# A change to a kernel

A Trainium2 kernel in raw Bass. Each change is traced through the code before it is run; then its result is given, and at the end why.

## The inputs

From the reference program:

~~~python
kernel_name = 'mk_early_fusion_d1_tok_img768_r4_4321bd'
~~~

The reference program's inputs, by name, type and shape:

~~~text
x: float32 [4, 3, 64, 64]
txt: float32 [4, 128, 192]
L0_tok_conv_w: float32 [192, 3, 4, 4]
L0_tok_conv_b: float32 [192]
L0_tok_k_w: float32 [96, 192]
L0_tok_k_b: float32 [96]
L0_tok_v_w: float32 [96, 192]
L0_tok_v_b: float32 [96]
L0_tok_q_w: float32 [96, 192]
L0_tok_q_b: float32 [96]
L0_tok_proj_w: float32 [192, 96]
L0_tok_proj_b: float32 [192]
L0_attn_Wqkv: float32 [192, 576]
L0_attn_bqkv: float32 [576]
L0_attn_Wb1: float32 [192, 128]
L0_attn_Wb2: float32 [128, 60]
L0_attn_temperature: float32 [1]
L0_attn_Wproj: float32 [192, 192]
L0_attn_bproj: float32 [192]
L0_attn_ln_w: float32 [192]
L0_attn_ln_b: float32 [192]
L0_attn_mn_w: float32 [16]
L0_attn_mn_b: float32 [16]
L0_ffn_router_w: float32 [8, 192]
L0_ffn_w1: float32 [8, 512, 192]
L0_ffn_w2: float32 [8, 192, 512]
~~~

## The kernel

This version passes the check below. Parts that the changes do not touch are left out, as marked.

~~~python
from contextlib import ExitStack
from math import log, prod
import concourse.bass as bass
from concourse import mybir
ALU = mybir.AluOpType
ACT = mybir.ActivationFunctionType
F32 = mybir.dt.float32
F16 = mybir.dt.float16
I32 = mybir.dt.int32
U32 = mybir.dt.uint32
AX_X = mybir.AxisListType.X
P = 128
B = 4
NI = 256
D = 192
DC = D // 2
KD = 96
NP1 = 3 * 4 * 4 + 1
CT = 3
T = B * CT
IT = NI // P
H = 12
DH = D // H
# ... lines 24 to 30 left out
R = 128
E = 8
# ... lines 33 to 40 left out
WIN = STEP + LAG
WINDOWS = [0] + list(range(LEAD - LAG, NS - LAG, STEP))
# ... lines 43 to 48 stand in the diff
W2L = W2H + MC * D
# ... lines 50 to 58 left out
def build(nc, A, x2_dram, y_dram, out):
    with ExitStack() as ctx:
        def sb(name, shape, dt=F32):
            return ctx.enter_context(nc.sbuf_tensor(name, shape, dt))
        def sem(name):
            return ctx.enter_context(nc.semaphore(name))
        bank = [ctx.enter_context(nc.psum_tensor(f"bank{i}", [P, 512], F32)) for i in range(8)]
        def parts_of(name, *shapes):
            sizes = [prod(s[1:]) for s in shapes]
            whole = places.setdefault(name, sb(name, [P, max_words[name]]) if name not in places else None)
            views, at_ = [], 0
            for shape, n in zip(shapes, sizes):
                view = whole[0:shape[0], at_:at_ + n]
                names = "abc"[:len(shape) - 1]
                if len(names) > 1:
                    view = view.rearrange("p (" + " ".join(names) + ") -> p " + " ".join(names), **dict(zip(names, shape[1:])))
                views.append(view)
                at_ += n
            assert at_ <= max_words[name]
            return views
# ... lines 79 to 84 left out
        bias_half = bias_half.bitcast(F16).rearrange("p (v n) -> p v n", v=2)
        bq, pr = parts_of("second_place", (1, 3 * D), (P, T, 4 * H))
        (x2,) = parts_of("second_place", (P, 2, CT * D))
# ... lines 88 to 98 stand in the diff
        ident16 = sb("ident16", [P, P], F16)
        causal = sb("causal", [P, P])
        before = sb("before", [P, P])
        ones = sb("ones", [P, P])
# ... lines 103 to 109 left out
        cwb = sb("cwb", [DC, 2, NP1])
        unit = sb("unit", [1, NP1])
# ... lines 112 to 118 stand in the diff
        vs = early[:, 4 * IT * NI:4 * IT * NI + B * IT * D].rearrange("p (t d) -> p t d", d=D)
        nmax = sb("nmax", [P, B * IT])
# ... lines 121 to 132 stand in the diff
        temp = sb("temp", [P, 1])
        htemp = sb("htemp", [P, 1])
        stat = sb("stat", [P, T, 6])
        mv = sb("mv", [P, T, 2])
        nwt = sb("nwt", [P, 6, CT * H])
# ... lines 138 to 142 left out
        ga = sb("ga", [P, T, 2 * H])
        gb = sb("gb", [P, T, 2 * H])
# ... lines 145 to 150 stand in the diff
        st_half = sb("st_half", [P, 2, 2, G * HG * VE], F16)
        den_sq = sb("den_sq", [P, 2, CT * H])
        den_eps = sb("den_eps", [P, 1])
        vmean = sb("vmean", [P, 2, H])
# ... lines 155 to 161 stand in the diff
        iota_p = sb("iota_p", [P, P])
        iota_p16 = sb("iota_p16", [P, P], F16)
        row1 = sb("row1", [P, 1])
        choice1 = sb("choice1", [P, 2 * T])
        sel = sb("sel", [P, 2, T, E])
# ... lines 167 to 209 left out
        s_lnb_mm = sem("lnb_mm")
# ... lines 211 to 216 stand in the diff
        s_g_mm = sem("g_mm")
# ... lines 218 to 238 left out
        s_vb_mm = sem("vb_mm")
# ... lines 240 to 259 left out
        s_t0_full = sem("t0_full")
        s_t0_free = sem("t0_free")
        s_t1_full = sem("t1_full")
        s_t1_free = sem("t1_free")
        s_at_mm = sem("at_mm")
        s_mask_done = sem("mask_done")
# ... lines 266 to 268 left out
        s_state32 = sem("state32")
# ... lines 270 to 273 left out
        s_o_ready = sem("o_ready")
        s_var_ready = sem("var_ready")
        s_ohat_ready = sem("ohat_ready")
        s_x2_ready = sem("x2_ready")
# ... lines 278 to 287 stand in the diff
        s_w_loaded = [sem(f"w_loaded{i}") for i in range(2 * T // CT)]
# ... lines 289 to 291 left out
        s_ls_ready = sem("ls_ready")
        s_ex_ready = sem("ex_ready")
        s_pb_ready = sem("pb_ready")
        s_sel_ready = sem("sel_ready")
# ... lines 296 to 320 left out
        s_first_added = sem("first_added")
# ... lines 322 to 339 stand in the diff
            ne = STG // width
            es = slice(0, ne) if half is None else slice(half * ne // 2, (half + 1) * ne // 2)
# ... lines 342 to 355 left out
        def _(sp):
# ... lines 357 to 359 left out
            def weights(n):
                kind, e0 = jobs[n]
                width = parts[kind][0]
# ... lines 363 to 368 left out
                    sp.dma_start(staging[n][:, 0:cols], w).then_inc(s_w_loaded[n], 16)
# ... lines 370 to 377 stand in the diff
                weights(n)
            sp.wait_ge(s_wqhigh_ready, 2)
            sp.wait_ge(s_biaslow_ready, 1)
            for v in range(2):
                sp.dma_start(w_half[D - P + v:D - P + v + 1, 1, 1, 0:3 * D], bias_half[:, v, :]).then_inc(s_bias_placed, 16)
# ... lines 383 to 403 left out
        def _(pool):
            step = [0]
            def link(ins):
                step[0] += 1
                ins.then_inc(s_pool_step, 1)
                pool.wait_ge(s_pool_step, step[0])
# ... lines 410 to 456 left out
            def rows_low(b):
                pool.wait_ge(s_xhi_ready, 2 * (b + 1))
                xrow, xf = xr[:, b % 2 * CT:(b % 2 + 1) * CT, :], x2[:, b % 2, :, :]
                pool.tensor_tensor(xrow[:, :, P:2 * P], xf[:, :, 0:P], xrow[:, :, 0:P], ALU.subtract).then_inc(s_xlo_ready, 1)
                pool.tensor_tensor(xrow[:, :, P + D:2 * D], xf[:, :, P:D], xrow[:, :, 2 * P:P + D], ALU.subtract).then_inc(s_xlo_ready, 1)
            pool.wait_ge(s_gated, 1)
            pool.wait_ge(s_vg_ready, 1)
            for t in range(1, T):
                if t < B:
                    pool.wait_ge(s_mask_done, 4 * t + 1)
                    gated_values(t)
# ... lines 468 to 476 stand in the diff
                if i >= 4:
# ... lines 478 to 502 left out
        def _(pe):
# ... lines 504 to 565 left out
                values(i)
# ... lines 567 to 580 stand in the diff
            himg(1)
            scores(3)
            prob_t(2)
# ... lines 584 to 589 stand in the diff
# ... lines 590 to 596 left out
            def projected(out_, t, c0, c1):
                x_, w = xT[:, t % 2], w_half[:, :, :, c0:c1]
                pe.matmul(out_, x_[:, 0], w[:, 0, 0], start=True, stop=False)
                pe.matmul(out_, x_[:, 1], w[:, 0, 0], start=False, stop=False)
                pe.matmul(out_, x_[:, 0], w[:, 1, 0], start=False, stop=False)
                pe.matmul(out_, x_[:, 2], w[:, 0, 1], start=False, stop=False)
                return pe.matmul(out_, x_[0:D - P + 2, 3], w[0:D - P + 2, 1, 1], start=False, stop=True)
            def queries_keys(t):
# ... lines 605 to 613 left out
                projected(bank[2 + t % 2][:, 0:2 * D], t, 0, 2 * D).then_inc(s_qk_mm, 1)
            def values_hidden(t):
# ... lines 616 to 622 stand in the diff
                    pe.wait_ge(s_gT_ready, t)
                pe.transpose(bank[6][:, 0:P], g1[:, t % 2, :], ident[:]).then_inc(s_gT_mm, 1)
            def params(t):
# ... lines 626 to 631 stand in the diff
# ... lines 632 to 640 left out
            def take(u):
                pe.wait_ge(s_t0_free, u)
                pe.wait_ge(s_t1_free, u)
# ... lines 644 to 710 left out
            def outputs_t(t):
# ... lines 712 to 714 left out
                pe.wait_ge(s_ohat_ready, b + 1)
# ... lines 716 to 718 left out
                mm.then_inc(s_t0_full, 1)
            def project(t):
# ... lines 721 to 745 stand in the diff
            state_step(0)
            for t in range(T + 1):
# ... lines 748 to 753 left out
                if 0 <= t - 4 < PT:
# ... lines 755 to 801 stand in the diff
            pe.matmul(bank[0][:, 0:T * E], before[:], mv_, start=True, stop=True)
            pe.matmul(bank[0][:, T * E:2 * T * E], ones[:], mv_, start=True, stop=True).then_inc(s_rank_mm, 1)
# ... lines 804 to 883 left out
        def _(act):
            def weights_high(n):
# ... lines 886 to 891 stand in the diff
                act.wait_ge(s_g_mm, i + 1)
                act.activation(gsb[:, i * 512:(i + 1) * 512], bank[7][0:NP1, :], ACT.Copy).then_inc(s_g_ready, 1)
# ... lines 894 to 908 left out
            def himg(b):
                act.wait_ge(s_himg_mm, b + 1)
                act.wait_ge(s_rinv_ready, b + 1)
                for n in range(IT):
                    i = b * IT + n
                    act.activation(h[:, b * CT + n, :], bank[5 + b % 2][:, n * D:(n + 1) * D], ACT.Copy, scale=rinv[:, i:i + 1]).then_inc(s_himg_ready, 1)
# ... lines 915 to 917 left out
            for b in range(B):
                himg(b)
# ... lines 920 to 929 stand in the diff
                    act.wait_ge(s_xT_mm, t - 1)
                act.activation(xs[:, t % 2, 0:P], xn[:, t % 2, 0:P], ACT.Copy).then_inc(s_xhigh_ready, 1)
                act.activation(xs[:, t % 2, 2 * P:P + D], xn[:, t % 2, P:D], ACT.Copy).then_inc(s_xhigh_ready, 1)
# ... lines 933 to 985 left out
            def rows_high(b):
                act.wait_ge(s_x2_ready, (b + 1) * CT)
                if b >= 2:
                    act.wait_ge(s_x2_stored[b % 2], 16)
                xrow, xf = xr[:, b % 2 * CT:(b % 2 + 1) * CT, :], x2[:, b % 2, :, :]
                act.activation(xrow[:, :, 0:P], xf[:, :, 0:P], ACT.Copy).then_inc(s_xhi_ready, 1)
                act.activation(xrow[:, :, 2 * P:P + D], xf[:, :, P:D], ACT.Copy).then_inc(s_xhi_ready, 1)
# ... lines 993 to 1001 left out
            for t in range(T + 1):
# ... lines 1003 to 1016 left out
                if 0 <= t - 4 < PT:
                    u = use["o", t - 4]
                    act.wait_ge(s_t0_full, u + 1)
                    act.activation(oT[0:DC, u % 2, :, :].rearrange("p c n -> p (c n)"), bank[0][0:DC, 0:2 * P], ACT.Copy).then_inc(s_t0_free, 1)
                if t in high_at:
# ... lines 1022 to 1055 stand in the diff
                    act.wait_ge(s_low_ready, i - 1)
# ... lines 1057 to 1079 left out
        def _(dve):
            step = [0]
            def link(ins):
                step[0] += 1
                ins.then_inc(s_step, 1)
                dve.wait_ge(s_step, step[0])
            def after(ins):
                step[0] += 1
                ins.then_inc(s_step, 1)
                return step[0]
            def rsqrt_steps(y, a, w):
                sq = nwt[:, 5, 0:w]
                yi = y.bitcast(I32)
                n = after(dve.tensor_scalar(yi, a.bitcast(I32), 1, None, ALU.logical_shift_right))
                yield
                dve.wait_ge(s_step, n)
                n = after(dve.tensor_scalar(yi, yi, -1.0, RSQRT_MAGIC, ALU.mult, ALU.add))
                for _ in range(3):
                    yield
                    dve.wait_ge(s_step, n)
                    n = after(dve.tensor_tensor(sq, y, y, ALU.mult))
                    yield
                    dve.wait_ge(s_step, n)
                    n = after(dve.scalar_tensor_tensor(out=sq, in0=sq, scalar=-0.5, in1=a, op0=ALU.mult, op1=ALU.mult))
                    yield
                    dve.wait_ge(s_step, n)
                    n = after(dve.scalar_tensor_tensor(out=y, in0=sq, scalar=1.5, in1=y, op0=ALU.add, op1=ALU.mult))
# ... lines 1107 to 1113 stand in the diff
            link(dve.memset(vg[:, :, 1, DH:VE], 0.0))
# ... lines 1115 to 1119 left out
            def weights_low(n, halves=(0, 1)):
                dve.wait_ge(s_w_high, n + 1)
                for half in halves:
                    w, high, low = staged(n, half)
                    ins = dve.scalar_tensor_tensor(out=low, in0=w, scalar=WS, in1=high, op0=ALU.mult, op1=ALU.subtract)
                if half == 1:
                    ins.then_inc(s_w_low, 1)
# ... lines 1127 to 1139 left out
            def biases():
# ... lines 1141 to 1147 stand in the diff
                for w, scale in ((slice(0, 2 * D), FS), (slice(2 * D, 3 * D), VS)):
                    n = after(dve.tensor_scalar(bq[:, w], bq[:, w], scale, None, ALU.mult))
# ... lines 1150 to 1161 stand in the diff
                link(dve.bn_stats(stat[:, t, :], src))
                link(dve.bn_aggr(mv[:, t, :], stat[:, t, :]))
            def two_norms(t0, t1):
                n = t1 - t0
                a, r = nwt[:, 0, 0:2 * n], nwt[:, 1, 0:2 * n]
                link(dve.tensor_scalar(a[:, 0:n], mv[:, t0:t1, 1], EPS, None, ALU.add))
                link(dve.scalar_tensor_tensor(out=a[:, n:2 * n], in0=a[:, 0:n], scalar=EPS, in1=mv[:, t0:t1, 1], op0=ALU.mult, op1=ALU.add))
# ... lines 1169 to 1174 stand in the diff
            def prob_t(b):
# ... lines 1176 to 1225 left out
            for t in range(T):
# ... lines 1227 to 1232 left out
                dve.scalar_tensor_tensor(out=eb[:, t % 2, :], in0=bank[2 + t % 2][:, 0:2 * D], scalar=0.0,
# ... lines 1234 to 1239 stand in the diff
                                         op0=ALU.add, op1=ALU.mult).then_inc(s_g1_ready, 1)
# ... lines 1241 to 1244 left out
            dve.tensor_tensor(gc[:], gb[:, :, 0:H], gb[:, :, H:2 * H], ALU.subtract).then_inc(s_dph_ready, 1)
# ... lines 1246 to 1252 left out
            dve.tensor_tensor(gc[:], gc[:], ga[:, :, 0:H], ALU.mult).then_inc(s_cos_ready, 1)
            dve.wait_ge(s_gate_tanh, 2)
            link(dve.tensor_scalar(gate1[:], gate1[:], 0.5, 1.5, ALU.mult, ALU.add))
            first = slice(0, CT * H)
            dve.tensor_tensor(v32[:, first, :], v32[:, first, :], gate1[:].rearrange("p t h -> p (t h)")[:, first].unsqueeze(2).broadcast_to([P, CT * H, DH]),
# ... lines 1258 to 1271 stand in the diff
                                      ALU.mult, ALU.add).then_inc(s_x2_ready, 1)
            def head_var(t):
# ... lines 1274 to 1301 stand in the diff
                    if t:
                        dve.wait_ge(s_atlow_ready, 4 * t)
                    for n in range(4):
                        i, g0 = n // 2, n % 2 * GB
                        dve.tensor_tensor(atm[:, i, g0:g0 + GB, :], bank[2 + n][:, 0:GB * P].rearrange("p (g l) -> p g l", g=GB),
                                          causal[:].unsqueeze(1).broadcast_to([P, GB, P]), ALU.mult).then_inc(s_mask_done, 1)
# ... lines 1308 to 1311 left out
                    if c < 2:
# ... lines 1313 to 1316 left out
                        dve.tensor_tensor(state[:], bank[7][:, 0:H * VE],
# ... lines 1318 to 1335 stand in the diff
                    for n in range(4):
                        i, g0 = n // 2, n % 2 * GB
                        dve.wait_ge(s_athigh_ready, 4 * t + n + 1)
                        dve.tensor_tensor(at_half[:, 1, i, g0:g0 + GB, :], atm[:, i, g0:g0 + GB, :], at_half[:, 0, i, g0:g0 + GB, :],
                                          ALU.subtract).then_inc(s_atlow_ready, 1)
                        go_on(chain)
                    if c < 2:
                        dve.wait_ge(s_sthigh_ready, 2 * b + c + 1)
                        dve.tensor_tensor(st_half[:, t % 2, 1, :], state[:], st_half[:, t % 2, 0, :], ALU.subtract).then_inc(s_state_ready, 1)
# ... lines 1345 to 1397 stand in the diff
            link(dve.tensor_tensor_scan(flat(inc), flat(keep), flat(tot), 0.0, ALU.mult, ALU.add))
            n_tiles = after(dve.tensor_scalar(cnti[:], inc[:, :, T - 1], float(P - 1), None, ALU.add))
            n_before = after(dve.tensor_tensor(tot, inc, tot, ALU.subtract))
            dve.wait_ge(s_step, n_tiles)
            n_tiles = after(dve.tensor_scalar(cnti[:], cnti[:], 7, None, ALU.logical_shift_right))
            dve.wait_ge(s_step, n_before)
# ... lines 1404 to 1436 left out
            for n, i in enumerate(WINDOWS):
                ins = dve.tensor_tensor(packf[:, n, :], expf[:, i:i + WIN], pow8[:], ALU.mult)
# ... lines 1439 to 1504 left out
            for b in SUM_ORDER:
                ts = range(b * CT, (b + 1) * CT)
# ... lines 1507 to 1518 left out
def kernel(**inputs):
# ... lines 1520 to 1529 left out
    wb2 = a["L0_attn_Wb2"].reshape(R, H, 5)
    lay = {
# ... lines 1532 to 1545 left out
        "mnw": np.tile(a["L0_attn_mn_w"], DC // DH)[:, None],
        "mnb": np.tile(a["L0_attn_mn_b"], DC // DH)[:, None],
# ... lines 1548 to 1563 left out
~~~

## The check

Each version is built for the chip and then run in the instruction-level simulator with its race detector on. The run must end, and the outputs must be finite and agree with the reference within bounds. A version can fail by a data race, a semaphore race, a deadlock, NaN or inf, wrong values, a read of memory that it has not written, or a refusal by the build. The simulator fills memory that was never written with NaN and refuses most reads of bytes that still belong to an earlier tile.

## Change 1, to the kernel above

~~~diff
--- before.py
+++ after.py
@@ -43,6 +43,7 @@
 assert WIN * 3 < 32 and LEAD <= WIN
 NTOK = T * P
 WS = 256.0
+RS = 64.0
 W1H, W1L = 0, FI
 W1BH, W1BL = 2 * FI, 3 * FI
 W2H = 4 * FI
@@ -88,11 +89,10 @@
         x2 = x2.rearrange("p b (c d) -> p b c d", d=D)
         xn, eb, th, g1, g1T, xs = parts_of("third_place", (P, 2, D), (P, 2, 2 * D), (P, 2, R), (P, 2, R), (P, 2, P), (P, 2 * D))
         xs = xs.bitcast(F16).rearrange("p (b n) -> p b n", b=2)
-        osq, x2T, keep, ls, ex, pb, tmp, selsum, tot, inc, sel2 = parts_of(
-            "third_place", (P, 2, H * DH), (DC, CT, 2 * P), (P, E, T), (P, T, E), (P, T, E), (P, T, E), (P, T, E), (P, T, E), (P, E, T), (P, E, T), (P, 2 * T * E))
+        osq, keep, ls, ex, pb, tmp, selsum, tot, inc, sel2 = parts_of(
+            "third_place", (P, 2, H * DH), (P, E, T), (P, T, E), (P, T, E), (P, T, E), (P, T, E), (P, T, E), (P, E, T), (P, E, T), (P, 2 * T * E))
         osq = osq.rearrange("p v (h e) -> p v h e", e=DH)
         sel2 = sel2.rearrange("p (k t e) -> p k t e", k=2, e=E)
-        x2T = x2T.rearrange("p b (c n) -> p b c n", n=P)
         wv, pjb = parts_of("fourth_place", (NP1, D), (1, D))
         (passed,) = parts_of("fourth_place", (1, NSP, E))
         ident = sb("ident", [P, P])
@@ -112,7 +112,7 @@
         axt = sb("axt", [KD, 3, NP1])
         mt = sb("mt", [NP1, NP1])
         at_half = sb("at_half", [P, 2, HG, G, P], F16)
-        wq = at_half[:].rearrange("p v i g l -> p (v i g l)").bitcast(F32)[:, 0:2 * (3 * D + R)].rearrange("p (c n) -> p c n", c=2)
+        wq = at_half[:].rearrange("p v i g l -> p (v i g l)").bitcast(F32)[:, 0:2 * (3 * D + R + E)].rearrange("p (c n) -> p c n", c=2)
         gsb = atm[:].rearrange("p i g l -> p (i g l)")[0:NP1, 0:B * NI]
         prob = early[:, 0:2 * IT * NI].rearrange("p (b n m) -> p b n m", b=2, n=IT)
         probT = early[:, 2 * IT * NI:4 * IT * NI].rearrange("p (b n m) -> p b n m", b=2, n=IT)
@@ -121,12 +121,13 @@
         nbias = sb("nbias", [P, B * IT])
         rsum = sb("rsum", [P, B * IT])
         rinv = sb("rinv", [P, B * IT])
-        h = sb("h", [P, T, D])
-        w_half = sb("w_half", [P, 2, 2, 3 * D + R], F16)
+        hr = sb("hr", [P, T, D + E])
+        h, raw = hr[:, :, 0:D], hr[:, :, D:D + E]
+        w_half = sb("w_half", [P, 2, 2, 3 * D + R + E], F16)
         lnw = sb("lnw", [P, 2])
         lnb = sb("lnb", [P, 2])
         wb2 = sb("wb2", [R, 4 * H])
-        wp = sb("wp", [DC + 1, 2, D])
+        wp = sb("wp", [DC + 1, 2, D + E])
         mnw = sb("mnw", [DC, 1])
         mnb = sb("mnb", [DC, 1])
         bp = sb("bp", [DC + 1, D])
@@ -145,6 +146,7 @@
         gc = sb("gc", [P, T, H])
         gd = sb("gd", [P, T, H])
         gate1 = sb("gate1", [P, T, H])
+        wpT = [v[:].rearrange("p t h -> p (t h)")[0:DC, 0:2 * (DC + 1)].rearrange("p (k n) -> p k n", k=2) for v in (ga, gb)]
         v32 = sb("v32", [P, T * H, DH])
         vg = sb("vg", [P, T * H, 2, VE], F16)
         state = sb("state", [P, G * HG * VE])
@@ -155,7 +157,8 @@
         oT = sb("oT", [DC + 1, CT, 2, P])
         xr = sb("xr", [P, 2 * CT, 2 * D], F16)
         wr = sb("wr", [DC, 2, E])
-        lg = sb("lg", [P, T, E])
+        std = sb("std", [P, T])
+        r2 = sb("r2", [P, T])
         wx = sb("wx", [P, E * XW], F16)
         by_expert = wx[:].rearrange("p (e c) -> p e c", c=XW)
         iota_e = sb("iota_e", [P, E])
@@ -211,6 +214,12 @@
         s_mnb_mm = sem("mnb_mm")
         s_wq_ready = sem("wq_ready")
         s_bq_ready = sem("bq_ready")
+        s_wr_ready = sem("wr_ready")
+        s_wpT_mm = sem("wpT_mm")
+        s_wpT_ready = sem("wpT_ready")
+        s_wpr_mm = sem("wpr_mm")
+        s_wpr_ready = sem("wpr_ready")
+        s_wr_loaded = sem("wr_loaded")
         s_wp_ready = sem("wp_ready")
         s_step = sem("step")
         s_ones_ready = sem("ones_ready")
@@ -278,10 +287,6 @@
         s_last_oT_mm = sem("last_oT_mm")
         s_last_oT = sem("last_oT")
         s_last_proj = sem("last_proj")
-        s_last_xT_mm = sem("last_xT_mm")
-        s_last_xT = sem("last_xT")
-        s_last_route = sem("last_route")
-        s_last_logits = sem("last_logits")
         s_xhi_ready = sem("xhi_ready")
         s_xlo_ready = sem("xlo_ready")
         s_x2_stored = [sem(f"x2_stored{i}") for i in range(2)]
@@ -322,18 +327,18 @@
         s_sum_ready = sem("sum_ready")
         s_out_done = sem("out_done")
         PT = T - CT
-        route_at = {CT * b + 8: b for b in range(B - 2)}
+        rows_at = {CT * b + 8: b for b in range(B - 2)}
         st_count = lambda t: t // CT * 2 + t % CT
         misc = [("tr", 0), ("tr", 1)]
         for t in range(T + 1):
-            misc += [("o", t - 4)] * (0 <= t - 4 < PT) + [(k, route_at.get(t)) for k in "xr" if t in route_at] + [("tr", t + 2)] * (t + 2 < T)
+            misc += [("o", t - 4)] * (0 <= t - 4 < PT) + [("tr", t + 2)] * (t + 2 < T)
         use = {k: n for n, k in enumerate(misc)}
         parts = {"w1a": (FI, P, W1H, W1L), "w1b": (FI, P, W1BH, W1BL), "w2": (MC * D, P, W2H, W2L)}
         jobs = [(k, e0) for k in parts for e0 in range(0, E, STG // parts[k][0])]
         FIRST = 4
         staging = [late[:, n * STG:(n + 1) * STG] if n < FIRST else early[:, n % 2 * STG:(n % 2 + 1) * STG] for n in range(len(jobs))]
-        high_at = {0: 4, 3: 5, 7: 6, 10: 7}
-        low_at = {2: 4, 5: 5}
+        high_at = {0: 4, 3: 5, 5: 6, 8: 7}
+        low_at = {2: 4, 5: 5, 7: 6, 10: 7}
         def staged(n, half=None):
             kind, e0 = jobs[n]
             width, _rows, high, low = parts[kind]
@@ -370,8 +375,8 @@
             weights(0)
             for b in range(B):
                 sp.dma_start(h[:, CT * b + IT, :], A["txt"][b]).then_inc(s_txt_loaded, 16)
-            for dst, src_ in ((wq, A["wq"]), (lnw[:], A["lnw"]), (lnb[:], A["lnb"]), (bq, A["bqkv"]),
-                             (wb2[:], A["wb2"]), (wp[0:DC, :, :], A["wp"]), (mnw[:], A["mnw"]), (mnb[:], A["mnb"]),
+            for dst, src_ in ((wq[:, :, 0:3 * D + R], A["wq"]), (lnw[:], A["lnw"]), (lnb[:], A["lnb"]), (bq, A["bqkv"]),
+                             (wb2[:], A["wb2"]), (wp[0:DC, :, 0:D], A["wp"]), (mnw[:], A["mnw"]), (mnb[:], A["mnb"]),
                              (bp[DC:DC + 1, :], A["bproj"]), (temp[:], A["temp"]), (wr[:], A["wr"])):
                 sp.dma_start(dst, src_).then_inc(s_attn_loaded, 16)
             for n in range(1, FIRST):
@@ -468,9 +473,9 @@
                 if t % CT == 2 and t // CT + 1 < B:
                     pool.wait_ge(s_mask_done, 4 * t + 1)
                     values_low(t // CT + 1)
-                if t - 1 in route_at:
+                if t - 2 in rows_at:
                     pool.wait_ge(s_mask_done, 4 * t + 1)
-                    rows_low(route_at[t - 1])
+                    rows_low(rows_at[t - 2])
             for b in range(1, B):
                 rows_low(b)
             def gather(i):
@@ -567,14 +572,17 @@
             prob_t(0)
             prob_t(1)
             pe.wait_ge(s_attn_loaded, 16 * 11)
+            pe.wait_ge(s_ones_ready, 1)
             pe.wait_ge(s_g_ready, 2)
+            for j in range(2):
+                pe.matmul(bank[7][:, D:D + E], ones[0:DC, :], wr[:, j, :], start=(j == 0), stop=(j == 1))
             for lo, hi, bk in ((0, 512, 4), (512, 3 * D, 7)):
                 for c in range(2):
                     rows = P if c == 0 else D - P
                     mm = pe.matmul(bank[bk][0:1, 0:hi - lo], lnb[0:rows, c:c + 1], wq[0:rows, c, lo:hi], start=(c == 0), stop=(c == 1))
             mm.then_inc(s_lnb_mm, 1)
             for c in range(2):
-                mm = pe.matmul(bank[7][DC:DC + 1, 0:D], mnb[:, 0:1], wp[0:DC, c, :], start=(c == 0), stop=(c == 1))
+                mm = pe.matmul(bank[7][DC:DC + 1, 0:D], mnb[:, 0:1], wp[0:DC, c, 0:D], start=(c == 0), stop=(c == 1))
             mm.then_inc(s_mnb_mm, 1)
             himg(0)
             scores(2)
@@ -584,6 +592,20 @@
             prob_t(3)
             himg(2)
             himg(3)
+            pe.wait_ge(s_wp_ready, 3)
+            for j in range(2):
+                rows = DC + j
+                for k in range(2):
+                    c0 = (2 * j + k) * (DC + 1)
+                    mm = pe.transpose(bank[7][0:DC, c0:c0 + rows], wp[0:rows, j, k * DC:(k + 1) * DC], ident[0:rows, 0:rows])
+                mm.then_inc(s_wpT_mm, 1)
+            pe.wait_ge(s_wpT_ready, 2)
+            pe.wait_ge(s_wr_ready, 1)
+            for j in range(2):
+                rows = DC + j
+                for k in range(2):
+                    mm = pe.matmul(bank[7][0:rows, 400 + j * E:400 + (j + 1) * E], wpT[j][:, k, 0:rows], wr[:, k, :], start=(k == 0), stop=(k == 1))
+            mm.then_inc(s_wpr_mm, 1)
             def x_t(t):
                 pe.wait_ge(s_xlow_ready, 2 * (t + 1))
                 if t >= 2:
@@ -616,7 +638,7 @@
                 if t >= 2:
                     pe.wait_ge(s_v_ready, t - 1)
                     pe.wait_ge(s_g1_ready, t - 1)
-                projected(bank[4 + t % 2][:, 0:D + R], t, 2 * D, 3 * D + R).then_inc(s_vb_mm, 1)
+                projected(bank[4 + t % 2][:, 0:D + R + E], t, 2 * D, 3 * D + R + E).then_inc(s_vb_mm, 1)
             def hidden_t(t):
                 pe.wait_ge(s_g1_ready, t + 1)
                 if t >= 1:
@@ -626,6 +648,8 @@
                 pe.wait_ge(s_gT_ready, t + 1)
                 if t >= 1:
                     pe.wait_ge(s_pr_ready, t)
+                else:
+                    pe.wait_ge(s_wpr_ready, 2)
                 pe.matmul(bank[7][:, 0:4 * H], g1T[:, t % 2, :], wb2[:], start=True, stop=True).then_inc(s_pr_mm, 1)
             x_t(0)
             for t in range(T + 2):
@@ -721,25 +745,10 @@
                 u = use["o", t]
                 pe.wait_ge(s_t0_free, u + 1)
                 if t == 0:
-                    pe.wait_ge(s_wp_ready, 3)
+                    pe.wait_ge(s_wpr_ready, 2)
                 for j in range(2):
-                    mm = pe.matmul(bank[1][:, 0:D], oT[0:DC + j, u % 2, j, :], wp[0:DC + j, j, :], start=(j == 0), stop=(j == 1))
+                    mm = pe.matmul(bank[1][:, 0:D + E], oT[0:DC + j, u % 2, j, :], wp[0:DC + j, j, :], start=(j == 0), stop=(j == 1))
                 mm.then_inc(s_t1_full, 1)
-            def route(b):
-                take(use["x", b])
-                pe.wait_ge(s_x2_ready, (b + 1) * CT)
-                for i in range(CT):
-                    for j in range(2):
-                        c0 = i % 2 * 2 * P + j * P
-                        mm = pe.transpose(bank[i // 2][0:DC, c0:c0 + P], x2[:, b % 2, i, j * DC:(j + 1) * DC], ident[:])
-                    if i:
-                        mm.then_inc((s_t0_full, s_t1_full)[i - 1], 1)
-                take(use["r", b])
-                for i in range(CT):
-                    for j in range(2):
-                        mm = pe.matmul(bank[i // 2][:, i % 2 * E:(i % 2 + 1) * E], x2T[:, i, j, :], wr[:, j, :], start=(j == 0), stop=(j == 1))
-                    if i:
-                        mm.then_inc((s_t0_full, s_t1_full)[i - 1], 1)
             heads_t(0)
             qk_products(0)
             heads_t(1)
@@ -755,47 +764,31 @@
                     project(t - 4)
                 if t < T:
                     numerators(t)
-                if t in route_at:
-                    route(route_at[t])
                 if t + 2 < T:
                     heads_t(t + 2)
-            def last_route(b):
-                pe.wait_ge(s_x2_ready, (b + 1) * CT)
-                n = 2 * (b - B + 2)
-                if n == 0:
-                    pe.wait_ge(s_o_ready, T)
-                    pe.wait_ge(s_state32, 2 * B)
-                b0 = 6 if n == 0 else 2
-                for i in range(CT):
-                    for j in range(2):
-                        c0 = i % 2 * 2 * P + j * P
-                        mm = pe.transpose(bank[b0 + i // 2][0:DC, c0:c0 + P], x2[:, b % 2, i, j * DC:(j + 1) * DC], ident[:])
-                    if i:
-                        mm.then_inc(s_last_xT_mm, 1)
-                pe.wait_ge(s_last_xT, n + 2)
-                for i in range(CT):
-                    for j in range(2):
-                        mm = pe.matmul(bank[n // 2][:, i * E:(i + 1) * E], x2T[:, i, j, :], wr[:, j, :], start=(j == 0), stop=(j == 1))
-                mm.then_inc(s_last_route, 1)
-            pe.wait_ge(s_ohat_ready, B)
-            pe.wait_ge(s_mask_done, 4 * T)
-            for i in range(CT):
+            def last_outputs_t(i):
+                mm = None
                 for j in range(2):
                     c0 = i % 2 * 2 * P + j * P
                     mm = pe.transpose(bank[2 + i // 2][0:DC, c0:c0 + P],
                                       o[:, (B - 1) % 2, i * H:(i + 1) * H, :].rearrange("p h e -> p (h e)")[:, j * DC:(j + 1) * DC], ident[:])
-                if i:
-                    mm.then_inc(s_last_oT_mm, 1)
-            for i in range(CT):
-                pe.wait_ge(s_last_oT, 1 + i // 2)
+                return mm
+            def last_project(i):
+                mm = None
                 for j in range(2):
-                    mm = pe.matmul(bank[4 + i // 2][:, i % 2 * D:(i % 2 + 1) * D], oT[0:DC + j, i, j, :], wp[0:DC + j, j, :], start=(j == 0), stop=(j == 1))
-                if i:
-                    mm.then_inc(s_last_proj, 1)
-            pe.wait_ge(s_t0_free, len(misc))
-            pe.wait_ge(s_t1_free, len(misc))
-            last_route(B - 2)
-            last_route(B - 1)
+                    mm = pe.matmul(bank[4 + i // 2][:, i % 2 * (D + E):(i % 2 + 1) * (D + E)], oT[0:DC + j, i, j, :], wp[0:DC + j, j, :], start=(j == 0), stop=(j == 1))
+                return mm
+            pe.wait_ge(s_ohat_ready, B)
+            pe.wait_ge(s_mask_done, 4 * T)
+            last_outputs_t(0)
+            last_outputs_t(1).then_inc(s_last_oT_mm, 1)
+            pe.wait_ge(s_last_oT, 1)
+            last_project(0)
+            last_project(1).then_inc(s_last_proj, 1)
+            pe.wait_ge(s_ohat_ready, B + 1)
+            last_outputs_t(2).then_inc(s_last_oT_mm, 1)
+            pe.wait_ge(s_last_oT, 2)
+            last_project(2).then_inc(s_last_proj, 1)
             pe.wait_ge(s_sel_ready, 1)
             pe.wait_ge(s_ones_ready, 1)
             mv_ = selsum.rearrange("p t e -> p (t e)")
@@ -886,6 +879,9 @@
                 w, high, _low = staged(n)
                 act.wait_ge(s_w_loaded[n], 16 * (2 if jobs[n][0] == "w1b" else 1))
                 act.activation(high, w, ACT.Copy, scale=WS).then_inc(s_w_high, 1)
+            for dst, src_ in ((wq[0:DC, 0, 3 * D + R:], A["wr"][:, 0, :]), (wq[DC:P, 0, 3 * D + R:], A["wr"][0:P - DC, 1, :]),
+                              (wq[0:D - P, 1, 3 * D + R:], A["wr"][P - DC:DC, 1, :]), (wq[D - P:P, 1, 3 * D + R:], A["wr"][P - DC:DC, 1, :])):
+                act.dma_start(dst, src_).then_inc(s_wr_loaded, 16)
             act.wait_ge(s_setup_mm, 2)
             act.activation(wv, bank[2][0:NP1, 0:D], ACT.Copy).then_inc(s_wv_ready, 1)
             for i in range(2):
@@ -920,10 +916,17 @@
                 if b + 2 < B:
                     softmax(b + 2)
                 if b == 1:
-                    act.wait_ge(s_wq_ready, 4)
+                    act.wait_ge(s_wq_ready, 5)
                     act.activation(w_half[:, 0, :, :], wq, ACT.Copy).then_inc(s_wqhigh_ready, 1)
                     act.wait_ge(s_bq_ready, 1)
                     act.activation(bias_half[:, 0, :], bq, ACT.Copy).then_inc(s_wqhigh_ready, 1)
+            for j in range(2):
+                act.wait_ge(s_wpT_mm, j + 1)
+                act.activation(wpT[j][:, :, 0:DC + j], bank[7][0:DC, 2 * j * (DC + 1):2 * (j + 1) * (DC + 1)].rearrange("p (k n) -> p k n", k=2)[:, :, 0:DC + j],
+                               ACT.Copy).then_inc(s_wpT_ready, 1)
+            act.wait_ge(s_wpr_mm, 1)
+            for j in range(2):
+                act.activation(wp[0:DC + j, j, D:D + E], bank[7][0:DC + j, 400 + j * E:400 + (j + 1) * E], ACT.Copy).then_inc(s_wpr_ready, 1)
             def x_high(t):
                 act.wait_ge(s_xn_ready, t + 1)
                 if t >= 2:
@@ -1022,34 +1025,16 @@
                     weights_high(high_at[t])
                 if t % CT == 1 and t // CT + 1 < B:
                     values_high(t // CT + 1)
-                if t in route_at:
-                    rb = route_at[t]
-                    u = use["x", rb]
-                    for i, n, full, free in ((0, 2, s_t0_full, s_t0_free), (1, 1, s_t1_full, s_t1_free)):
-                        act.wait_ge(full, u + 1)
-                        act.activation(x2T[:, 2 * i:2 * i + n, :, :].rearrange("p b c n -> p (b c n)"), bank[i][0:DC, 0:n * 2 * P], ACT.Copy).then_inc(free, 1)
-                    rows_high(rb)
-                    for i, n, full, free in ((0, 2, s_t0_full, s_t0_free), (1, 1, s_t1_full, s_t1_free)):
-                        t0 = rb * CT + 2 * i
-                        act.wait_ge(full, u + 2)
-                        act.activation(lg[:, t0:t0 + n, :].rearrange("p t e -> p (t e)"), bank[i][:, 0:n * E], ACT.Copy).then_inc(free, 1)
+                if t - 1 in rows_at:
+                    rows_high(rows_at[t - 1])
             act.wait_ge(s_t1_full, len(misc))
             for i, w in ((0, 4 * P), (1, 2 * P)):
                 act.wait_ge(s_last_oT_mm, i + 1)
                 act.activation(oT[0:DC, 2 * i:2 * i + w // (2 * P), :, :].rearrange("p b c n -> p (b c n)"), bank[2 + i][0:DC, 0:w], ACT.Copy).then_inc(s_last_oT, 1)
             for b in range(B - 2, B):
-                n = 2 * (b - B + 2)
-                if n:
-                    act.wait_ge(s_last_route, 1)
-                for i, w in ((0, 4 * P), (1, 2 * P)):
-                    act.wait_ge(s_last_xT_mm, n + i + 1)
-                    act.activation(x2T[:, 2 * i:2 * i + w // (2 * P), :, :].rearrange("p b c n -> p (b c n)"),
-                                   bank[(2 if n else 6) + i][0:DC, 0:w], ACT.Copy).then_inc(s_last_xT, 1)
-                act.wait_ge(s_last_route, n // 2 + 1)
-                act.activation(lg[:, b * CT:(b + 1) * CT, :].rearrange("p t e -> p (t e)"), bank[n // 2][:, 0:CT * E], ACT.Copy).then_inc(s_last_logits, 1)
                 rows_high(b)
             act.wait_ge(s_ls_ready, 1)
-            act.activation(ex, ls, ACT.Exp).then_inc(s_ex_ready, 1)
+            act.activation(ex, ex, ACT.Exp).then_inc(s_ex_ready, 1)
             def silu(i, k, first=False):
                 act.wait_ge(s_up_mm, i + 1)
                 if not first:
@@ -1107,7 +1092,7 @@
                 yield
                 dve.wait_ge(s_step, n)
             dve.memset(ones[:], 1.0).then_inc(s_ones_ready, 1)
-            dve.memset(w_half[D - P:D - P + 2, 1, 1, 3 * D:3 * D + R], 0.0).then_inc(s_ones_ready, 1)
+            dve.memset(w_half[D - P:D - P + 2, 1, 1, 3 * D:3 * D + R + E], 0.0).then_inc(s_ones_ready, 1)
             dve.memset(xT[D - P:D - P + 2, :, 3, :], 1.0).then_inc(s_ones_ready, 1)
             dve.memset(oT[DC:DC + 1, :, :, :], 1.0).then_inc(s_ones_ready, 1)
             link(dve.memset(vg[:, :, 0, DH:VE], 1.0))
@@ -1141,7 +1126,7 @@
                 dve.wait_ge(s_attn_loaded, 16 * 11)
                 dve.wait_ge(s_lnb_mm, 1)
                 dve.wait_ge(s_mnb_mm, 1)
-                dve.tensor_tensor(wp[DC:DC + 1, 1, :], bank[7][DC:DC + 1, 0:D], bp[DC:DC + 1, :], ALU.add).then_inc(s_wp_ready, 1)
+                dve.tensor_tensor(wp[DC:DC + 1, 1, 0:D], bank[7][DC:DC + 1, 0:D], bp[DC:DC + 1, :], ALU.add).then_inc(s_wp_ready, 1)
                 n = after(dve.tensor_tensor(bq[:, 0:512], bank[4][0:1, 0:512], bq[:, 0:512], ALU.add))
                 n = after(dve.tensor_tensor(bq[:, 512:3 * D], bank[7][0:1, 0:3 * D - 512], bq[:, 512:3 * D], ALU.add))
                 dve.wait_ge(s_step, n)
@@ -1150,12 +1135,19 @@
                 n = after(dve.tensor_scalar(htemp[:], temp[:], 0.1, 2.0, ALU.max, ALU.min))
                 dve.wait_ge(s_step, n)
                 centred(bq[:, 2 * D:3 * D], vmean[0:1, 0, :], s_bq_ready)
+                dve.wait_ge(s_wr_loaded, 16 * 4)
+                sums = bank[7][:, D:D + E].unsqueeze(1).broadcast_to([P, 2, E])
+                wrows = wq[:, :, 3 * D + R:]
+                n = after(dve.scalar_tensor_tensor(out=wrows, in0=sums, scalar=-1.0 / D, in1=wrows, op0=ALU.mult, op1=ALU.add))
+                dve.scalar_tensor_tensor(out=wr[:], in0=sums[0:DC], scalar=-1.0 / D, in1=wr[:], op0=ALU.mult, op1=ALU.add).then_inc(s_wr_ready, 1)
+                dve.wait_ge(s_step, n)
+                dve.tensor_scalar(wrows, wrows, RS, None, ALU.mult).then_inc(s_wq_ready, 1)
                 n = after(dve.tensor_scalar(htemp[:], htemp[:], 0.5, None, ALU.mult))
             def weight_scales():
                 for c in range(2):
                     n = after(dve.tensor_scalar(wq[:, c, 2 * D:3 * D], wq[:, c, 2 * D:3 * D], lnw[:, c:c + 1], VS, ALU.mult, ALU.mult))
                     dve.tensor_scalar(wq[:, c, 0:2 * D], wq[:, c, 0:2 * D], lnw[:, c:c + 1], FS, ALU.mult, ALU.mult).then_inc(s_wq_ready, 1)
-                    dve.tensor_scalar(wp[0:DC, c, :], wp[0:DC, c, :], mnw[:, 0:1], None, ALU.mult).then_inc(s_wp_ready, 1)
+                    dve.tensor_scalar(wp[0:DC, c, 0:D], wp[0:DC, c, 0:D], mnw[:, 0:1], None, ALU.mult).then_inc(s_wp_ready, 1)
                     dve.wait_ge(s_step, n)
                     centred(wq[:, c, 2 * D:3 * D], vmean[:, c, :], s_wq_ready)
             def moments(t, src):
@@ -1169,6 +1161,7 @@
                 for _ in rsqrt_steps(r, a, 2 * n):
                     pass
                 dve.tensor_copy(r12[:, t0:t1], r[:, n:2 * n])
+                dve.tensor_tensor(std[:, t0:t1], a[:, n:2 * n], r[:, n:2 * n], ALU.mult)
                 dve.scalar_tensor_tensor(out=nmr[:, t0:t1], in0=mv[:, t0:t1, 0], scalar=-1.0, in1=r[:, n:2 * n], op0=ALU.mult, op1=ALU.mult)
                 link(dve.tensor_tensor(a[:, 0:n], r[:, 0:n], a[:, n:2 * n], ALU.mult))
                 link(dve.scalar_tensor_tensor(out=sh[:, t0:t1], in0=a[:, 0:n], scalar=0.5, in1=r[:, n:2 * n], op0=ALU.mult, op1=ALU.mult))
@@ -1234,6 +1227,7 @@
                                          in1=eb[:, t % 2, :], op0=ALU.max, op1=ALU.add).then_inc(s_f32_ready, 1)
                 dve.wait_ge(s_tanh_ready, t + 1)
                 dve.wait_ge(s_v_ready, t + 1)
+                dve.tensor_scalar(raw[:, t, :], bank[4 + t % 2][:, D + R:D + R + E], std[:, t:t + 1], 1.0 / RS, ALU.mult, ALU.mult)
                 if t >= 2:
                     dve.wait_ge(s_gT_mm, t - 1)
                 dve.scalar_tensor_tensor(out=g1[:, t % 2, :], in0=th[:, t % 2, :], scalar=1.0, in1=bank[4 + t % 2][:, D:D + R],
@@ -1258,14 +1252,15 @@
                               ALU.mult).then_inc(s_gated, 1)
             def second_norm(b):
                 t0 = b * CT
-                va, r, nm = nwt[:, 2, 0:CT], nwt[:, 3, 0:CT], nwt[:, 4, 0:CT]
+                va, r, nm = nwt[:, 2, 0:CT], r2[:, t0:t0 + CT], nwt[:, 4, 0:CT]
                 n = after(dve.tensor_scalar(va, mv[:, t0:t0 + CT, 1], EPS, None, ALU.add))
                 yield
                 dve.wait_ge(s_step, n)
                 yield from rsqrt_steps(r, va, CT)
-                link(dve.scalar_tensor_tensor(out=nm, in0=mv[:, t0:t0 + CT, 0], scalar=-1.0, in1=r, op0=ALU.mult, op1=ALU.mult))
+                n = after(dve.scalar_tensor_tensor(out=nm, in0=mv[:, t0:t0 + CT, 0], scalar=-1.0, in1=r, op0=ALU.mult, op1=ALU.mult))
+                yield
+                dve.wait_ge(s_step, n)
                 if b >= 2:
-                    dve.wait_ge(s_t1_full, use["x", b - 2] + 1)
                     dve.wait_ge(s_xlo_ready, 2 * (b - 1))
                 for cc in range(CT):
                     dve.tensor_scalar(x2[:, b % 2, cc, :], h[:, t0 + cc, :], r[:, cc:cc + 1], nm[:, cc:cc + 1],
@@ -1274,28 +1269,41 @@
                 b, c = divmod(t, CT)
                 dve.wait_ge(s_o_ready, t + 1)
                 dve.tensor_reduce(nwt[:, 0, c * H:(c + 1) * H], osq[:, t % 2], AX_X, ALU.add).then_inc(s_var_ready, 1)
-            def head_norm(b):
-                ob = o[:, b % 2, :, :]
-                va, r = nwt[:, 0, :], nwt[:, 1, :]
-                dve.wait_ge(s_var_ready, (b + 1) * CT)
-                n = after(dve.scalar_tensor_tensor(out=va, in0=va, scalar=1.0 / DH, in1=den_sq[:, b % 2, :], op0=ALU.mult, op1=ALU.add))
-                yield
-                dve.wait_ge(s_step, n)
-                yield from rsqrt_steps(r, va, CT * H)
-                dve.tensor_tensor(ob, ob, r.unsqueeze(2).broadcast_to([P, CT * H, DH]), ALU.mult).then_inc(s_ohat_ready, 1)
+            def head_norm(b, c0=0, c1=CT):
+                w = slice(c0 * H, c1 * H)
+                ob = o[:, b % 2, w, :]
+                va, r = nwt[:, 0, w], nwt[:, 1, w]
+                dve.wait_ge(s_var_ready, b * CT + c1)
+                n = after(dve.scalar_tensor_tensor(out=va, in0=va, scalar=1.0 / DH, in1=den_sq[:, b % 2, w], op0=ALU.mult, op1=ALU.add))
+                yield
+                dve.wait_ge(s_step, n)
+                yield from rsqrt_steps(r, va, (c1 - c0) * H)
+                dve.tensor_tensor(ob, ob, r.unsqueeze(2).broadcast_to([P, (c1 - c0) * H, DH]), ALU.mult).then_inc(s_ohat_ready, 1)
+            def tile_sum(tt):
+                u = use["o", tt]
+                dve.wait_ge(s_t1_full, u + 1)
+                dve.tensor_tensor(hr[:, tt, :], bank[1][:, 0:D + E], hr[:, tt, :], ALU.add).then_inc(s_t1_free, 1)
+                yield
+                dve.wait_ge(s_t1_free, u + 1)
+                n = after(dve.bn_stats(stat[:, tt, :], h[:, tt, :]))
+                yield
+                dve.wait_ge(s_step, n)
+                n = after(dve.bn_aggr(mv[:, tt, :], stat[:, tt, :]))
+                yield
+                dve.wait_ge(s_step, n)
             def go_on(chain):
                 next(chain, None)
             def finish(chain):
                 for _ in chain:
                     pass
-            for t in range(T + 1):
+            for t in range(T):
                 chain = iter(())
                 b, c = divmod(t, CT)
                 if c == 1 and b:
                     chain = head_norm(b - 1)
                     go_on(chain)
-                if t in route_at:
-                    chain = second_norm(route_at[t])
+                if t in rows_at:
+                    chain = second_norm(rows_at[t])
                     go_on(chain)
                 if t < T:
                     dve.wait_ge(s_at_mm, t + 1)
@@ -1318,18 +1326,8 @@
                                           headmask[:].rearrange("p g h e -> p (g h e)"), ALU.mult).then_inc(s_state32, 1)
                         go_on(chain)
                 if t >= 5:
-                    tt = t - 5
-                    u = use["o", tt]
-                    dve.wait_ge(s_t1_full, u + 1)
-                    dve.tensor_tensor(h[:, tt, :], bank[1][:, 0:D], h[:, tt, :], ALU.add).then_inc(s_t1_free, 1)
-                    go_on(chain)
-                    dve.wait_ge(s_t1_free, u + 1)
-                    n = after(dve.bn_stats(stat[:, tt, :], h[:, tt, :]))
-                    go_on(chain)
-                    dve.wait_ge(s_step, n)
-                    n = after(dve.bn_aggr(mv[:, tt, :], stat[:, tt, :]))
-                    go_on(chain)
-                    dve.wait_ge(s_step, n)
+                    for _ in tile_sum(t - 5):
+                        go_on(chain)
                 if t in low_at:
                     weights_low(low_at[t])
                 if t < T:
@@ -1345,53 +1343,85 @@
                 finish(chain)
                 if t >= 1:
                     head_var(t - 1)
-            finish(head_norm(B - 1))
             def bt(v, n=E):
                 return v.unsqueeze(2).broadcast_to([P, T, n])
             def be(v):
                 return v.unsqueeze(1).broadcast_to([P, T, E])
+            def together(one, other):
+                for _ in one:
+                    go_on(other)
+            head_var(T - 1 - 1)
+            chain = head_norm(B - 1, 0, CT - 1)
+            go_on(chain)
+            together(chain, tile_sum(PT - 2))
             dve.wait_ge(s_iota_ready, 5)
             link(dve.memset(keep, 1.0))
             link(dve.memset(keep[:, :, 0:1], 0.0))
             for k in range(WIN // 2):
                 ins = dve.memset(pow8[:].rearrange("p (a k) -> p a k", a=2)[:, :, k], float(8 ** k))
             link(ins)
-            t0 = PT - 1
-            dve.wait_ge(s_t1_full, use["o", t0] + 1)
-            dve.tensor_tensor(h[:, t0, :], bank[1][:, 0:D], h[:, t0, :], ALU.add).then_inc(s_t1_free, 1)
-            dve.wait_ge(s_t1_free, len(misc))
-            moments(t0, h[:, t0, :])
-            finish(second_norm(B - 2))
-            for i, n in ((0, 2), (1, 1)):
-                ts = slice(PT + 2 * i, PT + 2 * i + n)
-                hs = h[:, ts, :].rearrange("p t d -> p (t d)")
-                dve.wait_ge(s_last_proj, i + 1)
-                link(dve.tensor_tensor(hs, bank[4 + i][:, 0:n * D], hs, ALU.add))
-            for t in range(PT, T):
-                ins = dve.bn_stats(stat[:, t, :], h[:, t, :])
-            link(ins)
-            for t in range(PT, T):
-                ins = dve.bn_aggr(mv[:, t, :], stat[:, t, :])
-            link(ins)
-            finish(second_norm(B - 1))
-            for n in range(len(jobs) - 2, len(jobs)):
-                weights_low(n)
-            dve.wait_ge(s_last_logits, 2)
+            head_var(T - 1)
+            chain = head_norm(B - 1, CT - 1, CT)
+            go_on(chain)
+            together(chain, tile_sum(PT - 1))
+            chain = second_norm(B - 2)
+            go_on(chain)
+            go_on(chain)
+            width = D + E
+            dve.wait_ge(s_last_proj, 1)
+            link(dve.tensor_tensor(hr[:, PT:T - 1, :], bank[4][:, 0:2 * width].rearrange("p (t d) -> p t d", t=2), hr[:, PT:T - 1, :], ALU.add))
+            for t in range(PT, T - 1):
+                go_on(chain)
+                dve.bn_stats(stat[:, t, :], h[:, t, :])
+            finish(chain)
+            dve.wait_ge(s_last_proj, 2)
+            link(dve.tensor_tensor(hr[:, T - 1, :], bank[5][:, 0:width], hr[:, T - 1, :], ALU.add))
             mx, e1, e2, b1, b2, rs, z = (small[:, n, :] for n in range(7))
-            link(dve.tensor_reduce(mx, lg[:], AX_X, ALU.max))
-            dve.tensor_tensor(ls, lg[:], bt(mx), ALU.subtract).then_inc(s_ls_ready, 1)
-            dve.wait_ge(s_ls_ready, 1)
             def first_of(eq, dst):
-                link(dve.tensor_tensor(eq, eq, be(iota_e[:]), ALU.mult))
-                link(dve.tensor_reduce(mx, eq, AX_X, ALU.min))
-                link(dve.tensor_tensor(dst, be(iota_e[:]), bt(mx), ALU.is_equal))
-            link(dve.tensor_scalar(tmp, ls, 0.0, None, ALU.is_equal))
-            first_of(tmp, sel[:, 0, :, :])
-            link(dve.scalar_tensor_tensor(out=pb, in0=sel[:, 0, :, :], scalar=-1e30, in1=ls, op0=ALU.mult, op1=ALU.add))
-            link(dve.tensor_reduce(mx, pb, AX_X, ALU.max))
-            link(dve.tensor_tensor(tmp, pb, bt(mx), ALU.is_equal))
-            first_of(tmp, sel[:, 1, :, :])
-            dve.tensor_tensor(selsum, sel[:, 0, :, :], sel[:, 1, :, :], ALU.add).then_inc(s_sel_ready, 1)
+                n = after(dve.tensor_tensor(eq, eq, be(iota_e[:]), ALU.mult))
+                yield
+                dve.wait_ge(s_step, n)
+                n = after(dve.tensor_reduce(mx, eq, AX_X, ALU.min))
+                yield
+                dve.wait_ge(s_step, n)
+                n = after(dve.tensor_tensor(dst, be(iota_e[:]), bt(mx), ALU.is_equal))
+                yield
+                dve.wait_ge(s_step, n)
+            def selection():
+                n = after(dve.tensor_reduce(mx, raw, AX_X, ALU.max))
+                yield
+                dve.wait_ge(s_step, n)
+                n = after(dve.tensor_tensor(ls, raw, bt(mx), ALU.subtract))
+                yield
+                dve.wait_ge(s_step, n)
+                n = after(dve.tensor_scalar(tmp, ls, 0.0, None, ALU.is_equal))
+                yield
+                dve.wait_ge(s_step, n)
+                yield from first_of(tmp, sel[:, 0, :, :])
+                n = after(dve.scalar_tensor_tensor(out=pb, in0=sel[:, 0, :, :], scalar=-1e30, in1=ls, op0=ALU.mult, op1=ALU.add))
+                yield
+                dve.wait_ge(s_step, n)
+                n = after(dve.tensor_reduce(mx, pb, AX_X, ALU.max))
+                yield
+                dve.wait_ge(s_step, n)
+                n = after(dve.tensor_tensor(tmp, pb, bt(mx), ALU.is_equal))
+                yield
+                dve.wait_ge(s_step, n)
+                yield from first_of(tmp, sel[:, 1, :, :])
+                dve.tensor_tensor(selsum, sel[:, 0, :, :], sel[:, 1, :, :], ALU.add).then_inc(s_sel_ready, 1)
+            def last_rows():
+                n = after(dve.bn_stats(stat[:, T - 1, :], h[:, T - 1, :]))
+                yield
+                dve.wait_ge(s_step, n)
+                for t in range(PT, T):
+                    n = after(dve.bn_aggr(mv[:, t, :], stat[:, t, :]))
+                yield
+                dve.wait_ge(s_step, n)
+                yield from second_norm(B - 1)
+            chain = last_rows()
+            together(selection(), chain)
+            finish(chain)
+            dve.tensor_tensor(ex, ls, bt(r2[:]), ALU.mult).then_inc(s_ls_ready, 1)
             dve.wait_ge(s_rank_mm, 1)
             link(dve.tensor_copy(tot, bank[0][:, T * E:2 * T * E].rearrange("p (t e) -> p e t", e=E)))
             flat = lambda v: v.rearrange("p e t -> p (e t)")
~~~

### Trace

1. The diff in order.
- `RS = 64.0`; `x2T` leaves `third_place`; `wq` (over `at_half`) and `w_half` grow by E = 8 columns.
- `hr` [P, T, 200] splits into `h` and `raw`; `wp` grows to 200 columns; `wpT` lies over `ga`, `gb`; `std` and `r2` are new, `lg` goes.
- Semaphores: `wr_ready`, `wpT_mm`, `wpT_ready`, `wpr_mm`, `wpr_ready` and `wr_loaded` are added, four last-route ones removed. `route_at` becomes `rows_at`; `misc`, `high_at` and `low_at` change.
- PE: column sums in bank 7, `wp` transposes and the wp·wr product in bank 7, wider projections, the route code removed, a split last projection.
- ACT: four DMAs of `wr`, copies of `wpT` and of the product, row and routing copies changed.
- DVE: centring, `std`, `raw`, `second_norm` into `r2`, split `head_norm`, `tile_sum`, loop now `range(T)`, a new tail with `selection` and `last_rows`.

2. Do the DMA slices cover `wq`'s new columns? c = 0 rows 0..95 take wr j = 0, rows 96..127 take j = 1 rows 0..31; c = 1 rows 0..63 take rows 32..95, and rows 64..127 get filler of 64 rows. Nothing stays unwritten. The size is 2·712 = 1424 words; the n loop with H = 12 heads gives `at_half` 12·128 = 1536 words. It fits.

3. Does the algebra hold? `std = a*r` over `a[:, n:2n]`, r its rsqrt, so sqrt(a). xn times centred wr times std, over RS, is h times centred wr. Adding o·wp·wr through `hr` and multiplying by `r2` gives the logits; x2 has zero mean, so centring is neutral. r2 is positive, so the top-two order on `raw` holds.

4. Could PE overwrite the sums in bank 7 columns 192..199 before DVE reads them? lnb uses columns 0..63 and mnb 0..191, and a start clears bits, not data. Transposes wait `s_wp_ready` ≥ 3. `biases()` carries the waits on `s_lnb_mm` and `s_mnb_mm`, `weight_scales()` has none in print yet overwrites `wq`, so biases gives count 1 and scales 2 and 3. Count 3 then follows the sums read. The calls themselves are in left-out lines; on this reading it closes.

5. `s_wq_ready`: one from the `wrows` scale, two from the `wq` scales, two from `centred`, total 5, matching ACT's wait of 5. `wr` is read by the sums matmul before `s_mnb_mm`, and rewritten after. PE waits `s_wr_ready` before the product. Closed.

6. The wpT exchange. PE increments `s_wpT_mm` after j = 0 and goes on to j = 1 in bank 7 columns 194..387, partitions 0..95. ACT needs only `s_wpT_mm` ≥ 1 to read bank 7 columns 0..192 of the same partitions. Is there a wait between? None: PE waits `s_wpT_ready` ≥ 2 only after both. The bytes are disjoint, but the Trainium skill's PSUM page says a TensorE write and a ScalarE read on one bank and quadrant at the same time raise a collision. ACT may be busy with its `himg(3)` activations while PE finishes four short transposes, so the overlap is possible, not certain.

7. `params(0)` waits `s_wpr_ready` ≥ 2, so bank 7 is free. `raw` reads bank 4 + t%2 columns 320..327 before the `g1` increment on the same engine, and PE waits `s_g1_ready`. The projected width of 328 stays in one bank; two widths of 200 give 400 in bank 4. All fit.

8. The DVE loop end. The bottom of the body is unchanged:
`if t >= 1: head_var(t - 1)`. The loop is now `for t in range(T)`. Trips: t = 1 runs head_var(0) (`s_var_ready` 1); t = 6 runs head_var(5) (6); the last, t = 11, runs head_var(10) (11). `tile_sum(t - 5)` runs 0..6, and the tail adds PT−2 = 7 and PT−1 = 8, so the projections are all consumed.

9. The tail then has `head_var(T - 1 - 1)`. Is this head_var(11)? It is head_var(10), a second time: the reduce of `osq[:, 0]` into `nwt[:, 0, 12:24]`, bringing `s_var_ready` to 12. `osq[:, 0]` still holds tile 10, since tile 11 uses slot 1, so the value is the same. The ordering differs.

10. Next is `chain = head_norm(B - 1, 0, CT - 1)` and `go_on(chain)`: the wait is `s_var_ready` ≥ 3·3 + 2 = 11. The loop's head_var(10) already supplies 11. The first instruction then reads and writes `nwt[:, 0, 0:24]` in place, directly behind the repeated reduce that writes `nwt[:, 0, 12:24]`. The only increment of that reduce is the twelfth. Does anything else hold it? `wait_ge(s_o_ready, 11)` lies before the reduce, and there is no `link`. The Trainium skill's VectorE page states that the DRAIN does not make a same-engine read-after-write safe and that a semaphore is needed. Nothing orders the pair.

11. The same shift repeats. `head_var(T - 1)` makes `s_var_ready` 13 and writes `nwt[:, 0, 24:36]`. `head_norm(B - 1, CT - 1, CT)` waits for 9 + 3 = 12, a count the duplicate met earlier. Its first instruction reads `nwt[:, 0, 24:36]` with the reduce just ahead unawaited. Here the bytes really change, so a stale variance is possible as well.

12. Other tail pieces, briefly. `last_rows` waits a step after the aggregations, whose single last step covers the earlier ones on the same engine. PE's `s_ohat_ready` waits of B and B + 1 match three whole norms plus two parts. No cycle shows: PE needs ohat 4, which DVE gives after tile sum 7, and project(8) comes before those waits. Nothing there hangs.

13. Weighing. The off-by-one count of `s_var_ready` leaves two adjacent vector pairs unordered on every schedule, since the code order and counts are fixed. The bank 7 overlap in step 6 is a second candidate of the same class, earlier in the run but dependent on timing. Numerically a simulated run may still look right, and the race detector would be what objects. The forecast is a data race, most firmly on `nwt[:, 0, :]` between `head_var` and `head_norm` in the tail.

Verdict before the run: it fails with a data race (chance of passing: 7 in 100).

### Result

The version failed with a data race.

~~~text
PsumBankConflict: PSUM bank conflict (core 0): Activation READ(bank7) and the earlier PE WRITE(bank7) both use PSUM bank 7, partitions 0-31, and nothing orders them: the earlier instruction is PE instruction #74 and engine Activation is only synchronized with PE instructions through #72.
Prior Instruction I-615 :  PE Matmult out=[dt.float32@bank7_set+291:[[512, 96], [1, 97]]] in=[dt.float32@ident_set:[[128, 97], [1, 97]], dt.float32@wp_set+296:[[400, 97], [1, 96]]] start_tensor_calc=True stop_tensor_calc=True is_transpose=True tile_size=(128, 128) tile_position=(0, 0)  update:S[wpT_mm]++1
Current Instruction I-3990 : ACT Activation wait:S[wpT_mm]>=1 out=[dt.float32@ga_set:[[288, 96], [97, 2], [1, 96]]] in=[dt.float32@bank7_set:[[512, 96], [97, 2], [1, 96]], 0, 1, 0] func=ActivationFunctionType.Copy  update:S[wpT_ready]++1
~~~

## Trying a fix

Step 6 found it: the bank 7 read behind `wpT_mm` >= 1 meets PE instruction #74, the j = 1 transpose at column 291, with order known only through #72. Both copies must await count 2. Steps 9 to 11's repeated `head_var(T - 1 - 1)` is removed too.

~~~diff
--- before.py
+++ after.py
@@ -922,5 +922,5 @@
                     act.activation(bias_half[:, 0, :], bq, ACT.Copy).then_inc(s_wqhigh_ready, 1)
             for j in range(2):
-                act.wait_ge(s_wpT_mm, j + 1)
+                act.wait_ge(s_wpT_mm, 2)
                 act.activation(wpT[j][:, :, 0:DC + j], bank[7][0:DC, 2 * j * (DC + 1):2 * (j + 1) * (DC + 1)].rearrange("p (k n) -> p k n", k=2)[:, :, 0:DC + j],
                                ACT.Copy).then_inc(s_wpT_ready, 1)
@@ -1351,5 +1351,4 @@
                 for _ in one:
                     go_on(other)
-            head_var(T - 1 - 1)
             chain = head_norm(B - 1, 0, CT - 1)
             go_on(chain)
~~~

All four transposes now end before either copy, and PE already waits for `s_wpT_ready` 2 before it writes bank 7 again; no cycle arises. Without the repeat, `s_var_ready` is 11 after tile 10 and 12 after tile 11, exactly what the two parts of `head_norm` await. The main risk is a fault hidden behind the first, in the reordered weight loads or the left-out lines. Chance of passing: 80 in 100.

The patched version passed the check.

The pass confirms that waiting for both pairs of transposes cures the reported conflict. It gives up the overlap of ACT's first copy with the second pair. Removing the repeated `head_var(T - 1 - 1)` restores the awaited counts, but no run tested that hunk alone, so its fault is recounted from the code and not proven. No other printed place needs mending, and the patched version was not run on a chip.

## Why change 1 failed

The deciding rule is the one of the message, which the Trainium skill's PSUM page also states: a TensorE write and a ScalarE read must not meet in one bank and quadrant, even at disjoint columns. Nothing guarded these lines before the change, because the `wpT` exchange is new.

By the PSUM page a chip would be harmed whenever the two accesses overlap: it raises `PSUM_COLLISION`, and colliding reads mostly return wrong data. Not run on a chip.

The trace in hindsight. Step 6 found the reported pair, but step 13 ranked it second, so the main cause forecast was not the one reported. Step 13 is false in calling the bank 7 overlap "dependent on timing" in contrast to counts that are "fixed". The missing order is fixed too: on every schedule ACT's first copy waits for 1, and only the last j = 1 transpose brings `s_wpT_mm` to 2. Only a physical overlap depends on timing, and the checker reports the missing order.

The `head_var` fault of steps 9 to 11 recounts correctly: increments 12 and 13 against waits of 11 and 12. No message settles it, since the failing run stopped at the bank 7 conflict and the patched version no longer has the repeat. Before the change, the loop's last trip supplied the one `head_var(T - 1)`, and the whole `head_norm(B - 1)` waited for its count of 12. Step 2 is false in calling rows 64..127 of c = 1 "filler": they repeat rows 32..95 of `wr` j = 1, and `projected` multiplies them with `x_[:, 2]` in `w[:, 0, 1]` over all partitions, so their values count. Step 2's 1536 words and step 4's call order rest on left-out lines.

To carry over. Where an engine evacuates a PSUM bank in parts, check every PE write to that bank and quadrant against each part's read: either the read waits for the write, or the write waits until that read has ended, even when the columns are disjoint.
